# A change to a kernel

A Trainium2 kernel in raw Bass. Each change is traced through the code before it is run; then its result is given, and at the end why.

## The inputs

From the reference program:

~~~python
kernel_name = 'mk_conv_preact_d1_conv_nchw2048_r4_e35d4c'
_drawn_inputs = setup_inputs
def setup_inputs(seed: int=0):
    np.random.seed(seed)
    _w = jnp.asarray
    def _rec_inputs():
        import jax
        import jax.numpy as jnp
        _gk = jax.random.key(seed)
        x = -0.0004039 + 1 * jax.random.normal(jax.random.fold_in(_gk, 1), (4, 512, 32, 48), jnp.float32)
        return x
    x = _rec_inputs()
    def _L0_conv_setup():
        import jax, jax.numpy as jnp
        import numpy as np
        key = jax.random.key(seed)
        k1, k2, k3 = jax.random.split(key, 3)
        N, C, H, W = (4, 512, 32, 48)
        feature = jax.random.normal(k1, (N, C, H, W), dtype=jnp.float32)
        conv_w = jax.random.normal(k2, (C, C, 1, 9), dtype=jnp.float32) * 0.01
        conv_b = jax.random.normal(k3, (C,), dtype=jnp.float32) * 0.01
        prelu_a = jnp.asarray(0.25, dtype=jnp.float32)
        return {'feature': feature, 'conv_w': conv_w, 'conv_b': conv_b, 'prelu_a': prelu_a}
    _L0_conv_all = _L0_conv_setup()
    _L0_conv_in = {k: v for k, v in _L0_conv_all.items() if k in ('conv_w', 'conv_b', 'prelu_a')}
    del _L0_conv_all
    return {'x': x, 'L0_conv_conv_w': _L0_conv_in['conv_w'], 'L0_conv_conv_b': _L0_conv_in['conv_b'], 'L0_conv_prelu_a': _L0_conv_in['prelu_a']}
def setup_inputs(seed=0):
    import zlib
    import numpy as np
    out = dict(_drawn_inputs(seed))
    spreads = {}
    factors = {'L0_conv_conv_b': 8.0}
    for name, (base, spread) in spreads.items():
        noise = np.random.default_rng([zlib.crc32(name.encode()), seed]).standard_normal(out[name].shape)
        drawn = base * np.exp(spread * noise) if base else spread * noise
        out[name] = jnp.asarray(drawn.astype(out[name].dtype))
    for name, factor in factors.items():
        out[name] = (out[name] * factor).astype(out[name].dtype)
    return out
~~~

## The kernel

This version passes the check below.

~~~python
from contextlib import ExitStack
import concourse.bass as bass
from concourse import mybir
ALU = mybir.AluOpType
ACT = mybir.ActivationFunctionType
F32 = mybir.dt.float32
P = 128
GROUP = 16
EPS = 1e-5
UNITS = [(0, 0), (0, 1), (0, 2), (0, 3), (1, 0), (1, 1), (1, 2), (2, 0), (3, 0),
         (2, 1), (3, 1), (2, 2), (3, 2), (1, 3), (2, 3), (3, 3)]
FIRST = [[(0, 0)],
         [(0, 1), (1, 0), (0, 2), (0, 3), (2, 0), (1, 1),
          (3, 0), (2, 1), (3, 1), (1, 2), (2, 2), (3, 2), (1, 3), (2, 3), (3, 3)]]
ORDER = [("part", 0), ("whole", 0), ("part", 1), ("part", 2), ("whole", 1), ("whole", 2), ("part", 3), ("whole", 3)]
PIECES = {13: [16, 32], 14: [16, 16, 16], 15: [16, 16, 16]}
BY_ACT = {**{b: (0, 32) for b in range(0, 12, 2)}, 1: (0, 16), 12: (0, 16), 14: (0, 16), 15: (0, 16)}
LAST_ORDER = [(what, o) for o in range(4) for what in ("part", "whole")]
BATCHES = [(0, 0, 4), (1, 0, 4), (2, 0, 4), (3, 0, 3), (3, 3, 4)]
KEEP_UP = {(9, 0): 6, (13, 1): 3, (14, 1): 4, (15, 1): 1}
SPREAD = [16, 16, 16, 32, 64]
EARLY = 8
CHUNK = 4
APART = 3
OWN = 3
LATER = 10
AHEAD = 2
PER_STEP = [3, 3, 3, 3, 4, 3, 3]
def scan_program(nc, x, w, par, out):
    KT, N, _, W, H = x.shape
    COLS = N * H
    FEAT = KT * COLS
    C = KT * P
    FWD = W - 1
    STEPS = 2 * FWD
    NBLK = KT * N
    BLK = W * H
    UNIT = 16
    FULL = UNIT * H
    LAST = len(BATCHES) - 1
    assert KT == 4 and N == 4 and W == 48 and FEAT == FULL
    with ExitStack() as ctx:
        def sb(name, shape):
            return ctx.enter_context(nc.sbuf_tensor(name, shape, F32))
        def sem(name):
            return ctx.enter_context(nc.semaphore(name))
        xin = sb("xin", [P, KT, N, W, H])
        state = sb("state", [P, W, KT, COLS])
        w_t = sb("w_t", [P, KT, C])
        above = sb("above", [P, 2, KT, COLS])
        below = sb("below", [P, 2, KT, COLS])
        same_group = sb("same_group", [P, P])
        params = sb("params", [P, KT + 1])
        centre = sb("centre", [P, P])
        negative = sb("negative", [P, KT + 1])
        minus_half = sb("minus_half", [P, N])
        eps = sb("eps", [P, 1])
        bstat = sb("bstat", [P, NBLK, 10, 3])
        chan = sb("chan", [P, KT, N, 2])
        dev2 = sb("dev2", [P, KT, N])
        shift = sb("shift", [P, 1])
        off = sb("off", [P, 1])
        off2 = sb("off2", [P, 1])
        goff2 = sb("goff2", [P, 1])
        var_eps = sb("var_eps", [P, KT, N])
        mean = sb("mean", [P, KT, N])
        rstd = sb("rstd", [P, KT, N])
        psum = ctx.enter_context(nc.psum_tensor("psum", [P, 8, FULL], F32))
        idle = psum[:, 3, 0:P]
        def spread(t, bank, at):
            k, n0, n1 = BATCHES[t]
            size = (n1 - n0) * SPREAD[t]
            return psum[:, bank, at:at + 2 * size].rearrange("p (v n r) -> p v n r", v=2, n=n1 - n0)
        def gsums(t):
            return spread(t, 7 if t == LAST else 6, 0)
        def gmean(t):
            return gsums(t)[:, 0]
        def gvar(t):
            return gsums(t)[:, 1]
        def gdev(t):
            return spread(t, 4, P)[:, 0]
        gshift = spread(LAST, 5, 0)[:, 0]
        goff = spread(LAST, 5, 0)[:, 1]
        def pieces(b):
            return PIECES.get(b, [W])
        x_loaded = [[sem(f"x_loaded{b}_{i}") for i in range(len(pieces(b)))] for b in range(NBLK)]
        w_loaded = [sem(f"w_loaded{k}") for k in range(KT)]
        params_loaded = sem("params_loaded")
        negated = sem("negated")
        counts_step = sem("counts_step")
        counts_set = sem("counts_set")
        group_step = sem("group_step")
        group_made = sem("group_made")
        act_step = sem("act_step")
        act_stats = sem("act_stats")
        stats_done = sem("stats_done")
        chan_done = sem("chan_done")
        dev_done = sem("dev_done")
        centre_step = sem("centre_step")
        centre_made = sem("centre_made")
        dev2_done = sem("dev2_done")
        gshift_done = sem("gshift_done")
        shift_kept = sem("shift_kept")
        off_done = sem("off_done")
        off2_done = sem("off2_done")
        goff_done = sem("goff_done")
        goff2_done = sem("goff2_done")
        gvar_done = sem("gvar_done")
        var_done = sem("var_done")
        last_var_done = sem("last_var_done")
        mean_kept = sem("mean_kept")
        rstd_done = sem("rstd_done")
        centred = sem("centred")
        early_done = sem("early_done")
        own_centred = sem("own_centred")
        first_done = sem("first_done")
        norm_done = sem("norm_done")
        tile_done = sem("tile_done")
        above_done = sem("above_done")
        below_done = sem("below_done")
        part_done = sem("part_done")
        state_ready = sem("state_ready")
        out_ready = sem("out_ready")
        input_added = sem("input_added")
        early_stored = sem("early_stored")
        stored = sem("stored")
        SROW, XROW = W * FEAT, NBLK * BLK
        def reg(eng, value, low, high):
            return value if isinstance(value, int) else eng.snap(value, min_val=low, max_val=high)
        def ready(eng, ap):
            eng.lower_ap(ap)
            return ap
        def state_tile(eng, step, o):
            return bass.AP(state, reg(eng, step * FEAT + o * COLS, 0, SROW - COLS), [[SROW, P], [1, COLS]])
        def state_step(eng, step):
            return bass.AP(state, reg(eng, step * FEAT, 0, SROW - FEAT), [[SROW, P], [H, NBLK], [1, H]])
        def xin_step(eng, step):
            return bass.AP(xin, reg(eng, step * H, 0, BLK - H), [[XROW, P], [BLK, NBLK], [1, H]])
        def source(j, forward):
            return j if forward else j * -1 + STEPS
        def target(j, forward):
            return j + 1 if forward else j * -1 + (STEPS - 1)
        def loop(eng, first, last, body):
            n = (last - first) // 2
            if n > 1:
                with eng.Fori(0, n) as turn:
                    for u in range(2):
                        body(turn * 2 + (first + u), (first + u) % 2)
                first += 2 * n
            for j in range(first, last):
                body(j, j % 2)
        def units(b):
            found = []
            begin = 0
            mine = BY_ACT.get(b, (0, 0))
            for i, size in enumerate(pieces(b)):
                w0 = begin
                begin += size
                while w0 < begin:
                    by_act = w0 == mine[0] and mine[1] > 0
                    w1 = mine[1] if by_act else w0 + UNIT
                    assert w1 <= begin
                    found.append((w0, w1, i, by_act))
                    w0 = w1
            return found
        def record(b, i):
            return sum(1 if by_act else 2 for _, _, _, by_act in units(b)[:i])
        def x_part(b, w0, w1):
            return xin[:, b // N, b % N, w0:w1, :].rearrange("p w h -> p (w h)")
        act_blocks = sorted(BY_ACT)
        free = {step: state[:, W - step, :, :] for step in range(1, APART + 1)}
        block = ctx.enter_context(nc.Block())
        @block.sync
        def _(sp):
            for b in range(NBLK):
                w0 = 0
                for i, size in enumerate(pieces(b)):
                    sp.dma_start(xin[:, b // N, b % N, w0:w0 + size, :],
                                 x[b // N, b % N, :, w0:w0 + size, :]).then_inc(x_loaded[b][i], 16)
                    w0 += size
            for k in range(KT):
                sp.dma_start(w_t[:, k, :], w[k * P:(k + 1) * P, :]).then_inc(w_loaded[k], 16)
            for i in range(FWD):
                step = W - 1 - i
                sp.wait_ge(out_ready, i + 1)
                sp.dma_start(out[step], free[step] if step in free else state[:, step, :, :]).then_inc(
                    early_stored if i < APART else stored, 16)
            sp.wait_ge(state_ready, 4 * (STEPS - 1) + KT - 1)
            sp.dma_start(out[0, :, 0:KT - 1, :], state[:, 0, 0:KT - 1, :]).then_inc(stored, 16)
            sp.wait_ge(state_ready, 4 * STEPS)
            sp.dma_start(out[0, :, KT - 1, :], state[:, 0, KT - 1, :]).then_inc(stored, 16)
            sp.wait_ge(early_stored, 16 * APART)
            sp.wait_ge(stored, 16 * (FWD - APART + 2))
        @block.tensor
        def _(pe):
            def spread_over(t, values):
                k, n0, n1 = BATCHES[t]
                return values[:, k, n0:n1].unsqueeze(2).to_broadcast([P, n1 - n0, SPREAD[t]])
            def group_deviations(t):
                pe.wait_ge(chan_done, t + 1)
                nc.tensor.matmul(gdev(t), centre[:, :], spread_over(t, chan[:, :, :, 0]),
                                 start=True, stop=True).then_inc(dev_done, 1)
            def group_sums(t):
                k, n0, n1 = BATCHES[t]
                if 0 < t < LAST:
                    pe.wait_ge(var_done, t)
                both = chan[:, k, n0:n1, :].rearrange("p n v -> p v n").unsqueeze(3)
                nc.tensor.matmul(gsums(t), same_group[:, :], both.to_broadcast([P, 2, n1 - n0, SPREAD[t]]),
                                 start=True, stop=False)
            def group_variances(t):
                pe.wait_ge(dev2_done, t + 1)
                nc.tensor.matmul(gvar(t), same_group[:, :], spread_over(t, dev2),
                                 start=False, stop=True).then_inc(gvar_done, 1)
            def last_shift():
                pe.wait_ge(act_step, len(act_blocks))
                first = bstat[:, NBLK - 1, 0, 1:2]
                nc.tensor.matmul(gshift, same_group[:, :], first.unsqueeze(2).to_broadcast([P, 1, SPREAD[LAST]]),
                                 start=True, stop=True).then_inc(gshift_done, 1)
            def last_sums():
                def alike(values):
                    return values.unsqueeze(2).to_broadcast([P, 1, SPREAD[LAST]])
                pe.wait_ge(chan_done, LAST + 1)
                nc.tensor.matmul(gvar(LAST), same_group[:, :], spread_over(LAST, chan[:, :, :, 1]),
                                 start=True, stop=False)
                pe.wait_ge(off_done, 1)
                nc.tensor.matmul(goff, same_group[:, :], alike(off[:, :]), start=True, stop=True).then_inc(goff_done, 1)
                pe.wait_ge(off2_done, 1)
                nc.tensor.matmul(gvar(LAST), same_group[:, :], alike(off2[:, :]),
                                 start=False, stop=True).then_inc(gvar_done, 1)
            def keep_up(b, i):
                pe.wait_ge(x_loaded[b][i], 16)
                with pe.Fori(0, KEEP_UP[b, i]):
                    for _ in range(2):
                        nc.tensor.matmul(idle, same_group[:, :], same_group[:, :], start=True, stop=True)
            def first_units(units):
                for k, o in units:
                    if o == 0:
                        pe.wait_ge(w_loaded[k], 16)
                        if k < KT - 1:
                            pe.wait_ge(early_done, k * (EARLY // CHUNK) + 1)
                        else:
                            pe.wait_ge(first_done, 1)
                    mm = nc.tensor.matmul(psum[:, o, 0:COLS], w_t[:, k, o * P:(o + 1) * P], state[:, 0, k, :],
                                          start=k == 0, stop=k == KT - 1)
                    if k == KT - 1:
                        mm.then_inc(tile_done, 1)
            pe.wait_ge(group_made, 1)
            pe.wait_ge(centre_made, 1)
            for t in range(2):
                group_deviations(t)
                group_sums(t)
                group_variances(t)
            keep_up(9, 0)
            group_deviations(2)
            group_sums(2)
            group_variances(2)
            keep_up(13, 1)
            keep_up(14, 1)
            group_deviations(3)
            group_sums(3)
            last_shift()
            keep_up(15, 1)
            group_variances(3)
            first_units(FIRST[0])
            last_sums()
            first_units(FIRST[1])
            def slot(forward):
                def body(j, par):
                    xs = [ready(pe, state_tile(pe, source(j, forward), k)) for k in range(KT)]
                    before = [reg(pe, j * 4 + (k - 3), 1, 4 * STEPS) for k in range(KT)]
                    seen = set()
                    for k, o in UNITS:
                        if k not in seen:
                            seen.add(k)
                            pe.wait_ge(state_ready, before[k])
                        mm = nc.tensor.matmul(psum[:, 4 * par + o, 0:COLS], w_t[:, k, o * P:(o + 1) * P],
                                              xs[k], start=k == 0, stop=k == 3)
                        if k == 3:
                            mm.then_inc(tile_done, 1)
                return body
            loop(pe, 1, FWD, slot(True))
            loop(pe, FWD, STEPS, slot(False))
        @block.scalar
        def _(act):
            act.dma_start(params[:, :], par[:, :]).then_inc(params_loaded, 16)
            act.wait_ge(counts_set, 4)
            junk = state[:, W - 2:W, :, :].rearrange("p w k c -> p (w k c)")
            def unit_stats(nth):
                b = act_blocks[nth]
                i, (w0, w1, piece, _) = next((i, u) for i, u in enumerate(units(b)) if u[3])
                rec = bstat[:, b, record(b, i), :]
                size = (w1 - w0) * H
                act.wait_ge(x_loaded[b][piece], 16)
                nc.scalar.activation(junk[:, 0:size], x_part(b, w0, w1), ACT.Identity, scale=1.0 / size,
                                     accum_out=rec[:, 1:2]).then_inc(act_step, 1)
                act.wait_ge(act_step, nth + 1)
                nc.scalar.activation(junk[:, 0:size], x_part(b, w0, w1), ACT.Square, scale=-1.0, bias=rec[:, 1:2],
                                     accum_out=rec[:, 2:3]).then_inc(act_stats, 1)
                act.wait_ge(act_stats, nth + 1)
            def square_deviations(t):
                k, n0, n1 = BATCHES[t]
                act.wait_ge(dev_done, t + 1)
                nc.scalar.activation(dev2[:, k, n0:n1], gdev(t)[:, :, 0], ACT.Square).then_inc(dev2_done, 1)
            def group_values(t):
                k, n0, n1 = BATCHES[t]
                act.wait_ge(gvar_done, t + 1)
                nc.scalar.activation(var_eps[:, k, n0:n1], gvar(t)[:, :, 0], ACT.Identity,
                                     bias=eps[:, 0:1]).then_inc(var_done, 1)
                nc.scalar.activation(mean[:, k, n0:n1], gmean(t)[:, :, 0], ACT.Identity).then_inc(mean_kept, 1)
            unit_stats(0)
            act.wait_ge(params_loaded, 16)
            nc.scalar.mul(negative[:, :], params[:, :], -1.0).then_inc(negated, 1)
            unit_stats(1)
            unit_stats(2)
            unit_stats(3)
            square_deviations(0)
            group_values(0)
            unit_stats(4)
            unit_stats(5)
            square_deviations(1)
            group_values(1)
            unit_stats(6)
            unit_stats(7)
            square_deviations(2)
            group_values(2)
            unit_stats(8)
            unit_stats(9)
            square_deviations(3)
            act.wait_ge(gshift_done, 1)
            nc.scalar.activation(shift[:, :], gshift[:, :, 0], ACT.Identity).then_inc(shift_kept, 1)
            group_values(3)
            act.wait_ge(negated, 1)
            def body(j, par):
                nth = [reg(act, j * 4 + (o + 1), 1, 4 * STEPS) for o in range(KT)]
                for o in range(KT):
                    act.wait_ge(tile_done, nth[o])
                    z = psum[:, 4 * par + o, 0:COLS]
                    nc.scalar.activation(above[:, par, o, :], z, ACT.Relu, bias=params[:, o:o + 1],
                                         scale=1.0).then_inc(above_done, 1)
                    nc.scalar.activation(below[:, par, o, :], z, ACT.Relu, bias=negative[:, o:o + 1],
                                         scale=-1.0).then_inc(below_done, 1)
            loop(act, 0, STEPS, body)
        @block.vector
        def _(dve):
            def unit_stats(b, i):
                w0, w1, piece, _ = units(b)[i]
                dve.wait_ge(x_loaded[b][piece], 16)
                return nc.vector.bn_stats(bstat[:, b, record(b, i):record(b, i) + 2, :].rearrange("p r v -> p (r v)"),
                                          x_part(b, w0, w1))
            def block_stats(b):
                for i, u in enumerate(units(b)):
                    if not u[3]:
                        last = unit_stats(b, i)
                last.then_inc(stats_done, 1)
            def channel_stats(b):
                dve.wait_ge(stats_done, b + 1)
                if b in act_blocks:
                    dve.wait_ge(act_stats, act_blocks.index(b) + 1)
                used = record(b, len(units(b)))
                return nc.vector.bn_aggr(chan[:, b // N, b % N, :],
                                         bstat[:, b, 0:used, :].rearrange("p r v -> p (r v)"))
            def normalise(n, k, w0, w1):
                return nc.vector.tensor_scalar(
                    state[:, w0:w1, k, n * H:(n + 1) * H], xin[:, k, n, w0:w1, :],
                    mean[:, k, n:n + 1], rstd[:, k, n:n + 1], ALU.subtract, ALU.mult)
            dve.wait_ge(counts_set, 4)
            for b in range(NBLK - 2):
                block_stats(b)
                if b % N != 0:
                    channel_stats(b - 1)
                if b % N == N - 1:
                    channel_stats(b).then_inc(chan_done, 1)
            b = NBLK - 1
            unit_stats(b - 1, 1)
            channel_stats(b - 2)
            unit_stats(b - 1, 2).then_inc(stats_done, 1)
            channel_stats(b - 1).then_inc(chan_done, 1)
            unit_stats(b, 1)
            unit_stats(b, 2).then_inc(stats_done, 1)
            channel_stats(b).then_inc(chan_done, 1)
            k, n = KT - 1, N - 1
            dve.wait_ge(shift_kept, 1)
            dve.wait_ge(chan_done, LAST + 1)
            nc.vector.tensor_scalar(off[:, :], chan[:, k, n:N, 0], shift[:, :], None,
                                    ALU.subtract).then_inc(off_done, 1)
            dve.wait_ge(off_done, 1)
            nc.vector.tensor_scalar(off2[:, :], off[:, :], off[:, :], None, ALU.mult).then_inc(off2_done, 1)
            dve.wait_ge(goff_done, 1)
            nc.vector.tensor_scalar(goff2[:, :], goff[:, :, 0], goff[:, :, 0], None,
                                    ALU.mult).then_inc(goff2_done, 1)
            dve.wait_ge(gvar_done, LAST + 1)
            dve.wait_ge(goff2_done, 1)
            nc.vector.tensor_scalar(var_eps[:, k, n:N], gvar(LAST)[:, :, 0], goff2[:, :], EPS,
                                    ALU.subtract, ALU.add).then_inc(last_var_done, 1)
            nc.vector.tensor_scalar(mean[:, k, n:N], goff[:, :, 0], shift[:, :], None,
                                    ALU.add).then_inc(mean_kept, 1)
            def alike(values, w0, w1):
                return values[:, k, :].unsqueeze(1).unsqueeze(3).to_broadcast([P, w1 - w0, N, H])
            def own(w0, w1):
                return state[:, w0:w1, k, :].rearrange("p w (n h) -> p w n h", n=N)
            def own_subtract(w0, w1):
                nc.vector.tensor_tensor(own(w0, w1), xin[:, k, :, w0:w1, :].rearrange("p n w h -> p w n h"),
                                        alike(mean, w0, w1), ALU.subtract).then_inc(own_centred, 1)
            def own_multiply(w0, w1):
                return nc.vector.tensor_tensor(own(w0, w1), own(w0, w1), alike(rstd, w0, w1), ALU.mult)
            dve.wait_ge(mean_kept, LAST + 1)
            own_subtract(0, 1)
            dve.wait_ge(own_centred, 1)
            dve.wait_ge(rstd_done, LAST + 1)
            own_multiply(0, 1).then_inc(first_done, 1)
            own_subtract(1, OWN)
            dve.wait_ge(own_centred, 2)
            own_multiply(1, OWN)
            def slot(forward, order=ORDER):
                def body(j, par):
                    sts = [ready(dve, state_tile(dve, target(j, forward), o)) for o in range(KT)]
                    nth = [reg(dve, j * 4 + (o + 1), 1, 4 * STEPS) for o in range(KT)]
                    def part(o):
                        dve.wait_ge(above_done, nth[o])
                        nc.vector.tensor_tensor(sts[o], above[:, par, o, :], sts[o], ALU.add).then_inc(part_done, 1)
                    def whole(o):
                        dve.wait_ge(part_done, nth[o])
                        dve.wait_ge(below_done, nth[o])
                        nc.vector.scalar_tensor_tensor(sts[o], below[:, par, o, :], negative[:, KT:KT + 1], sts[o],
                                                       ALU.mult, ALU.add).then_inc(state_ready, 1)
                    for what, o in order:
                        (part if what == "part" else whole)(o)
                return body
            later = [(n, KT - 1, OWN, EARLY) for n in range(N)]
            later += [(n, KT - 2, CHUNK, EARLY) for n in range(N)]
            OWNED = len(later)
            later += [(n, k, w0, w0 + LATER) for w0 in range(EARLY, W, LATER) for k in range(KT) for n in range(N)]
            assert (W - EARLY) % LATER == 0
            done = [AHEAD]
            for j in range(len(later)):
                if done[-1] < len(later):
                    done.append(done[-1] + (PER_STEP[j] if j < len(PER_STEP) else 2))
            beside = len(done) - 1
            def normalise_more(first, last):
                for q, (n, k, w0, w1) in enumerate(later[first:last]):
                    ins = normalise(n, k, w0, w1)
                    if first + q in (N - 1, OWNED - 1) or first + q >= OWNED and (first + q + 1 - OWNED) % NBLK == 0:
                        ins.then_inc(norm_done, 1)
            normalise_more(0, AHEAD)
            dve.wait_ge(first_done, 1)
            dve.wait_ge(early_done, (KT - 2) * (EARLY // CHUNK) + 1)
            dve.wait_ge(negated, 1)
            for j in range(beside):
                if j + 1 == OWN:
                    assert done[j] >= N, "normalised too late"
                    dve.wait_ge(norm_done, 1)
                if j + 1 == CHUNK:
                    assert done[j] >= OWNED, "normalised too late"
                    dve.wait_ge(norm_done, 2)
                if j + 1 >= EARLY and (j + 1 - EARLY) % LATER == 0:
                    chunks = 1 + (j + 1 - EARLY) // LATER
                    assert done[j] >= OWNED + chunks * NBLK, "normalised too late"
                    dve.wait_ge(norm_done, 2 + chunks)
                slot(True)(j, j % 2)
                normalise_more(done[j], done[j + 1])
            dve.wait_ge(norm_done, 2 + (len(later) - OWNED) // NBLK)
            loop(dve, beside, FWD, slot(True))
            def add_input(step):
                place = ready(dve, state_step(dve, step))
                return nc.vector.tensor_tensor(place, place, ready(dve, xin_step(dve, step)), ALU.add)
            def slot_out(j, par):
                slot(False)(j, par)
                add_input(source(j, False)).then_inc(out_ready, 1)
            def add_apart(step):
                nc.vector.tensor_tensor(free[step].rearrange("p k (n h) -> p (k n) h", n=N), state_step(dve, step),
                                        xin_step(dve, step), ALU.add).then_inc(out_ready, 1)
            add_input(0).then_inc(input_added, 1)
            dve.wait_ge(input_added, 1)
            loop(dve, FWD, STEPS - APART, slot_out)
            dve.wait_ge(early_stored, 16 * APART)
            dve.wait_ge(state_ready, 4 * (STEPS - APART))
            add_apart(APART)
            for j in range(STEPS - APART, STEPS - 1):
                slot(False)(j, j % 2)
                dve.wait_ge(state_ready, 4 * (j + 1))
                add_apart(target(j, False))
            slot(False, LAST_ORDER)(STEPS - 1, (STEPS - 1) % 2)
        @block.gpsimd
        def _(pool):
            nc.gpsimd.memset(bstat[:, :, :, :], float(FULL)).then_inc(counts_step, 1)
            pool.wait_ge(counts_step, 1)
            nc.gpsimd.memset(bstat[:, 0:12:2, 0, 0:1], float(2 * FULL)).then_inc(counts_set, 2)
            nc.gpsimd.memset(minus_half[:, :], -0.5).then_inc(counts_set, 1)
            nc.gpsimd.memset(eps[:, :], EPS).then_inc(counts_set, 1)
            groups = same_group[:, :].rearrange("p (a b) -> p a b", b=GROUP)
            nc.gpsimd.memset(same_group[:, :], 1.0 / GROUP).then_inc(group_step, 1)
            pool.wait_ge(group_step, 1)
            nc.gpsimd.affine_select(out=groups, in_=groups, compare_op=ALU.is_ge, fill=0.0, base=0,
                                    pattern=[[-GROUP, P // GROUP], [0, GROUP]],
                                    channel_multiplier=1).then_inc(group_step, 1)
            pool.wait_ge(group_step, 2)
            nc.gpsimd.affine_select(out=groups, in_=groups, compare_op=ALU.is_ge, fill=0.0, base=GROUP - 1,
                                    pattern=[[GROUP, P // GROUP], [0, GROUP]],
                                    channel_multiplier=-1).then_inc(group_made, 1)
            pool.wait_ge(group_made, 1)
            nc.gpsimd.tensor_scalar(centre[:, :], same_group[:, :], -1.0, None, ALU.mult).then_inc(centre_step, 1)
            pool.wait_ge(centre_step, 1)
            nc.gpsimd.affine_select(out=centre[:, :], in_=centre[:, :], compare_op=ALU.not_equal,
                                    fill=1.0 - 1.0 / GROUP, base=0, pattern=[[-1, P]],
                                    channel_multiplier=1).then_inc(centre_made, 1)
            pool.wait_ge(counts_set, 4)
            def scale(t):
                k, n0, n1 = BATCHES[t]
                pool.wait_ge(*((last_var_done, 1) if t == LAST else (var_done, t + 1)))
                nc.gpsimd.tensor_tensor(rstd[:, k, n0:n1], var_eps[:, k, n0:n1], minus_half[:, n0:n1],
                                        ALU.pow).then_inc(rstd_done, 1)
            def early(values, k, w0, w1):
                return values[:, k, :].unsqueeze(1).unsqueeze(3).to_broadcast([P, w1 - w0, N, H])
            def place(k, w0, w1):
                return state[:, w0:w1, k, :].rearrange("p w (n h) -> p w n h", n=N)
            def subtract(k, w0, w1):
                nc.gpsimd.tensor_tensor(place(k, w0, w1), xin[:, k, :, w0:w1, :].rearrange("p n w h -> p w n h"),
                                        early(mean, k, w0, w1), ALU.subtract).then_inc(centred, 1)
            def multiply(k, w0, w1, nth):
                pool.wait_ge(centred, nth)
                nc.gpsimd.tensor_tensor(place(k, w0, w1), place(k, w0, w1), early(rstd, k, w0, w1),
                                        ALU.mult).then_inc(early_done, 1)
            nth = 0
            for t in range(KT - 1):
                scale(t)
                pool.wait_ge(mean_kept, t + 1)
                pool.wait_ge(rstd_done, t + 1)
                for w0 in range(0, EARLY if t < KT - 2 else CHUNK, CHUNK):
                    subtract(t, w0, w0 + CHUNK)
                    nth += 1
                    multiply(t, w0, w0 + CHUNK, nth)
            scale(LAST - 1)
            scale(LAST)
def kernel(**inputs):
    import numpy as np
    import concourse.bacc as bacc
    from concourse.bass_utils import run_bass_kernel_spmd
    x = np.asarray(inputs["x"])
    N, C, H, W = x.shape
    KT = C // P
    taps = np.asarray(inputs["L0_conv_conv_w"])
    bias = np.asarray(inputs["L0_conv_conv_b"]).reshape(KT, P).T
    slope = np.broadcast_to(np.asarray(inputs["L0_conv_prelu_a"]).reshape(1, 1), (P, 1))
    arrays = {
        "in_x": x.reshape(N, KT, P, H, W).transpose(1, 0, 2, 4, 3),
        "in_w": taps[:, :, 0, taps.shape[3] // 2].T,
        "in_par": np.concatenate([bias, slope], axis=1),
    }
    arrays = {name: np.ascontiguousarray(a) for name, a in arrays.items()}
    nc = bacc.Bacc("TRN2", target_bir_lowering=False, num_devices=1, dynamic_dma_scratch_size=1024)
    aps = [nc.dram_tensor(name, a.shape, mybir.dt.from_np(a.dtype), kind="ExternalInput").ap()
           for name, a in arrays.items()]
    out = nc.dram_tensor("out_y", (W, P, KT, N * H), F32, kind="ExternalOutput").ap()
    scan_program(nc, *aps, out)
    r = run_bass_kernel_spmd(nc, [arrays], core_ids=[0])
    y = r.results[0]["out_y"].reshape(W, P, KT, N, H)
    return np.ascontiguousarray(y.transpose(3, 2, 1, 4, 0).reshape(N, C, H, W))
~~~

## The check

Each version is built for the chip and then run in the instruction-level simulator with its race detector on. The run must end, and the outputs must be finite and agree with the reference within bounds. A version can fail by a data race, a semaphore race, a deadlock, NaN or inf, wrong values, a read of memory that it has not written, or a refusal by the build. The simulator fills memory that was never written with NaN and refuses most reads of bytes that still belong to an earlier tile.

## Change 1, to the kernel above

~~~diff
--- before.py
+++ after.py
@@ -9,23 +9,21 @@
 EPS = 1e-5
 UNITS = [(0, 0), (0, 1), (0, 2), (0, 3), (1, 0), (1, 1), (1, 2), (2, 0), (3, 0),
          (2, 1), (3, 1), (2, 2), (3, 2), (1, 3), (2, 3), (3, 3)]
-FIRST = [[(0, 0)],
-         [(0, 1), (1, 0), (0, 2), (0, 3), (2, 0), (1, 1),
-          (3, 0), (2, 1), (3, 1), (1, 2), (2, 2), (3, 2), (1, 3), (2, 3), (3, 3)]]
+FIRST = [UNITS[:1], UNITS[1:]]
 ORDER = [("part", 0), ("whole", 0), ("part", 1), ("part", 2), ("whole", 1), ("whole", 2), ("part", 3), ("whole", 3)]
 PIECES = {13: [16, 32], 14: [16, 16, 16], 15: [16, 16, 16]}
 BY_ACT = {**{b: (0, 32) for b in range(0, 12, 2)}, 1: (0, 16), 12: (0, 16), 14: (0, 16), 15: (0, 16)}
 LAST_ORDER = [(what, o) for o in range(4) for what in ("part", "whole")]
 BATCHES = [(0, 0, 4), (1, 0, 4), (2, 0, 4), (3, 0, 3), (3, 3, 4)]
-KEEP_UP = {(9, 0): 6, (13, 1): 3, (14, 1): 4, (15, 1): 1}
+KEEP_UP = {(9, 0): 6, (13, 1): 3, (14, 1): 3, (15, 1): 2}
 SPREAD = [16, 16, 16, 32, 64]
 EARLY = 8
 CHUNK = 4
 APART = 3
 OWN = 3
 LATER = 10
-AHEAD = 2
-PER_STEP = [3, 3, 3, 3, 4, 3, 3]
+AHEAD = 1
+PER_STEP = [3, 3, 4, 3, 4, 3, 3]
 def scan_program(nc, x, w, par, out):
     KT, N, _, W, H = x.shape
     COLS = N * H
@@ -58,9 +56,9 @@
         bstat = sb("bstat", [P, NBLK, 10, 3])
         chan = sb("chan", [P, KT, N, 2])
         dev2 = sb("dev2", [P, KT, N])
-        shift = sb("shift", [P, 1])
-        off = sb("off", [P, 1])
+        minus_shift = sb("minus_shift", [P, 1])
         off2 = sb("off2", [P, 1])
+        zero_eps = sb("zero_eps", [P, 2])
         goff2 = sb("goff2", [P, 1])
         var_eps = sb("var_eps", [P, KT, N])
         mean = sb("mean", [P, KT, N])
@@ -80,7 +78,7 @@
         def gdev(t):
             return spread(t, 4, P)[:, 0]
         gshift = spread(LAST, 5, 0)[:, 0]
-        goff = spread(LAST, 5, 0)[:, 1]
+        goffs2 = spread(LAST, 5, 0)[:, 1]
         def pieces(b):
             return PIECES.get(b, [W])
         x_loaded = [[sem(f"x_loaded{b}_{i}") for i in range(len(pieces(b)))] for b in range(NBLK)]
@@ -101,9 +99,8 @@
         dev2_done = sem("dev2_done")
         gshift_done = sem("gshift_done")
         shift_kept = sem("shift_kept")
-        off_done = sem("off_done")
+        gmean_done = sem("gmean_done")
         off2_done = sem("off2_done")
-        goff_done = sem("goff_done")
         goff2_done = sem("goff2_done")
         gvar_done = sem("gvar_done")
         var_done = sem("var_done")
@@ -196,6 +193,10 @@
             def spread_over(t, values):
                 k, n0, n1 = BATCHES[t]
                 return values[:, k, n0:n1].unsqueeze(2).to_broadcast([P, n1 - n0, SPREAD[t]])
+            def means_and_variances(t):
+                k, n0, n1 = BATCHES[t]
+                both = chan[:, k, n0:n1, :].rearrange("p n v -> p v n").unsqueeze(3)
+                return both.to_broadcast([P, 2, n1 - n0, SPREAD[t]])
             def group_deviations(t):
                 pe.wait_ge(chan_done, t + 1)
                 nc.tensor.matmul(gdev(t), centre[:, :], spread_over(t, chan[:, :, :, 0]),
@@ -204,9 +205,7 @@
                 k, n0, n1 = BATCHES[t]
                 if 0 < t < LAST:
                     pe.wait_ge(var_done, t)
-                both = chan[:, k, n0:n1, :].rearrange("p n v -> p v n").unsqueeze(3)
-                nc.tensor.matmul(gsums(t), same_group[:, :], both.to_broadcast([P, 2, n1 - n0, SPREAD[t]]),
-                                 start=True, stop=False)
+                return nc.tensor.matmul(gsums(t), same_group[:, :], means_and_variances(t), start=t < LAST, stop=t == LAST)
             def group_variances(t):
                 pe.wait_ge(dev2_done, t + 1)
                 nc.tensor.matmul(gvar(t), same_group[:, :], spread_over(t, dev2),
@@ -216,17 +215,16 @@
                 first = bstat[:, NBLK - 1, 0, 1:2]
                 nc.tensor.matmul(gshift, same_group[:, :], first.unsqueeze(2).to_broadcast([P, 1, SPREAD[LAST]]),
                                  start=True, stop=True).then_inc(gshift_done, 1)
+            def last_begin():
+                pe.wait_ge(counts_set, 6)
+                begin = zero_eps[:, :].unsqueeze(2).unsqueeze(3).to_broadcast([P, 2, 1, SPREAD[LAST]])
+                nc.tensor.matmul(gsums(LAST), same_group[:, :], begin, start=True, stop=False)
             def last_sums():
-                def alike(values):
-                    return values.unsqueeze(2).to_broadcast([P, 1, SPREAD[LAST]])
                 pe.wait_ge(chan_done, LAST + 1)
-                nc.tensor.matmul(gvar(LAST), same_group[:, :], spread_over(LAST, chan[:, :, :, 1]),
-                                 start=True, stop=False)
-                pe.wait_ge(off_done, 1)
-                nc.tensor.matmul(goff, same_group[:, :], alike(off[:, :]), start=True, stop=True).then_inc(goff_done, 1)
+                group_sums(LAST).then_inc(gmean_done, 1)
                 pe.wait_ge(off2_done, 1)
-                nc.tensor.matmul(gvar(LAST), same_group[:, :], alike(off2[:, :]),
-                                 start=False, stop=True).then_inc(gvar_done, 1)
+                nc.tensor.matmul(goffs2, same_group[:, :], off2[:, :].unsqueeze(2).to_broadcast([P, 1, SPREAD[LAST]]),
+                                 start=True, stop=True).then_inc(gvar_done, 1)
             def keep_up(b, i):
                 pe.wait_ge(x_loaded[b][i], 16)
                 with pe.Fori(0, KEEP_UP[b, i]):
@@ -259,8 +257,9 @@
             group_deviations(3)
             group_sums(3)
             last_shift()
+            last_begin()
+            group_variances(3)
             keep_up(15, 1)
-            group_variances(3)
             first_units(FIRST[0])
             last_sums()
             first_units(FIRST[1])
@@ -283,20 +282,26 @@
         @block.scalar
         def _(act):
             act.dma_start(params[:, :], par[:, :]).then_inc(params_loaded, 16)
-            act.wait_ge(counts_set, 4)
+            act.wait_ge(counts_set, 6)
             junk = state[:, W - 2:W, :, :].rearrange("p w k c -> p (w k c)")
-            def unit_stats(nth):
+            def act_unit(nth):
                 b = act_blocks[nth]
                 i, (w0, w1, piece, _) = next((i, u) for i, u in enumerate(units(b)) if u[3])
-                rec = bstat[:, b, record(b, i), :]
-                size = (w1 - w0) * H
-                act.wait_ge(x_loaded[b][piece], 16)
-                nc.scalar.activation(junk[:, 0:size], x_part(b, w0, w1), ACT.Identity, scale=1.0 / size,
+                return bstat[:, b, record(b, i), :], x_part(b, w0, w1), (w1 - w0) * H, x_loaded[b][piece]
+            def unit_mean(nth):
+                rec, part, size, loaded = act_unit(nth)
+                act.wait_ge(loaded, 16)
+                nc.scalar.activation(junk[:, 0:size], part, ACT.Identity, scale=1.0 / size,
                                      accum_out=rec[:, 1:2]).then_inc(act_step, 1)
+            def unit_squares(nth):
+                rec, part, size, _ = act_unit(nth)
                 act.wait_ge(act_step, nth + 1)
-                nc.scalar.activation(junk[:, 0:size], x_part(b, w0, w1), ACT.Square, scale=-1.0, bias=rec[:, 1:2],
+                nc.scalar.activation(junk[:, 0:size], part, ACT.Square, scale=-1.0, bias=rec[:, 1:2],
                                      accum_out=rec[:, 2:3]).then_inc(act_stats, 1)
                 act.wait_ge(act_stats, nth + 1)
+            def unit_stats(nth):
+                unit_mean(nth)
+                unit_squares(nth)
             def square_deviations(t):
                 k, n0, n1 = BATCHES[t]
                 act.wait_ge(dev_done, t + 1)
@@ -324,11 +329,19 @@
             square_deviations(2)
             group_values(2)
             unit_stats(8)
-            unit_stats(9)
+            unit_mean(9)
             square_deviations(3)
+            unit_squares(9)
+            group_values(3)
             act.wait_ge(gshift_done, 1)
-            nc.scalar.activation(shift[:, :], gshift[:, :, 0], ACT.Identity).then_inc(shift_kept, 1)
-            group_values(3)
+            nc.scalar.activation(minus_shift[:, :], gshift[:, :, 0], ACT.Identity, scale=-1.0).then_inc(shift_kept, 1)
+            act.wait_ge(shift_kept, 1)
+            act.wait_ge(chan_done, LAST + 1)
+            nc.scalar.activation(off2[:, :], chan[:, KT - 1, N - 1:N, 0], ACT.Square,
+                                 bias=minus_shift[:, :]).then_inc(off2_done, 1)
+            act.wait_ge(gmean_done, 1)
+            nc.scalar.activation(goff2[:, :], gmean(LAST)[:, :, 0], ACT.Square,
+                                 bias=minus_shift[:, :]).then_inc(goff2_done, 1)
             act.wait_ge(negated, 1)
             def body(j, par):
                 nth = [reg(act, j * 4 + (o + 1), 1, 4 * STEPS) for o in range(KT)]
@@ -363,7 +376,7 @@
                 return nc.vector.tensor_scalar(
                     state[:, w0:w1, k, n * H:(n + 1) * H], xin[:, k, n, w0:w1, :],
                     mean[:, k, n:n + 1], rstd[:, k, n:n + 1], ALU.subtract, ALU.mult)
-            dve.wait_ge(counts_set, 4)
+            dve.wait_ge(counts_set, 6)
             for b in range(NBLK - 2):
                 block_stats(b)
                 if b % N != 0:
@@ -379,21 +392,13 @@
             unit_stats(b, 2).then_inc(stats_done, 1)
             channel_stats(b).then_inc(chan_done, 1)
             k, n = KT - 1, N - 1
-            dve.wait_ge(shift_kept, 1)
-            dve.wait_ge(chan_done, LAST + 1)
-            nc.vector.tensor_scalar(off[:, :], chan[:, k, n:N, 0], shift[:, :], None,
-                                    ALU.subtract).then_inc(off_done, 1)
-            dve.wait_ge(off_done, 1)
-            nc.vector.tensor_scalar(off2[:, :], off[:, :], off[:, :], None, ALU.mult).then_inc(off2_done, 1)
-            dve.wait_ge(goff_done, 1)
-            nc.vector.tensor_scalar(goff2[:, :], goff[:, :, 0], goff[:, :, 0], None,
-                                    ALU.mult).then_inc(goff2_done, 1)
+            dve.wait_ge(gmean_done, 1)
+            nc.vector.tensor_scalar(mean[:, k, n:N], gmean(LAST)[:, :, 0], 1.0, None,
+                                    ALU.mult).then_inc(mean_kept, 1)
             dve.wait_ge(gvar_done, LAST + 1)
             dve.wait_ge(goff2_done, 1)
-            nc.vector.tensor_scalar(var_eps[:, k, n:N], gvar(LAST)[:, :, 0], goff2[:, :], EPS,
+            nc.vector.tensor_scalar(var_eps[:, k, n:N], gvar(LAST)[:, :, 0], goff2[:, :], goffs2[:, :, 0],
                                     ALU.subtract, ALU.add).then_inc(last_var_done, 1)
-            nc.vector.tensor_scalar(mean[:, k, n:N], goff[:, :, 0], shift[:, :], None,
-                                    ALU.add).then_inc(mean_kept, 1)
             def alike(values, w0, w1):
                 return values[:, k, :].unsqueeze(1).unsqueeze(3).to_broadcast([P, w1 - w0, N, H])
             def own(w0, w1):
@@ -405,10 +410,10 @@
                 return nc.vector.tensor_tensor(own(w0, w1), own(w0, w1), alike(rstd, w0, w1), ALU.mult)
             dve.wait_ge(mean_kept, LAST + 1)
             own_subtract(0, 1)
+            own_subtract(1, OWN)
             dve.wait_ge(own_centred, 1)
             dve.wait_ge(rstd_done, LAST + 1)
             own_multiply(0, 1).then_inc(first_done, 1)
-            own_subtract(1, OWN)
             dve.wait_ge(own_centred, 2)
             own_multiply(1, OWN)
             def slot(forward, order=ORDER):
@@ -487,6 +492,8 @@
             nc.gpsimd.memset(bstat[:, 0:12:2, 0, 0:1], float(2 * FULL)).then_inc(counts_set, 2)
             nc.gpsimd.memset(minus_half[:, :], -0.5).then_inc(counts_set, 1)
             nc.gpsimd.memset(eps[:, :], EPS).then_inc(counts_set, 1)
+            nc.gpsimd.memset(zero_eps[:, 0:1], 0.0).then_inc(counts_set, 1)
+            nc.gpsimd.memset(zero_eps[:, 1:2], EPS).then_inc(counts_set, 1)
             groups = same_group[:, :].rearrange("p (a b) -> p a b", b=GROUP)
             nc.gpsimd.memset(same_group[:, :], 1.0 / GROUP).then_inc(group_step, 1)
             pool.wait_ge(group_step, 1)
@@ -503,7 +510,7 @@
             nc.gpsimd.affine_select(out=centre[:, :], in_=centre[:, :], compare_op=ALU.not_equal,
                                     fill=1.0 - 1.0 / GROUP, base=0, pattern=[[-1, P]],
                                     channel_multiplier=1).then_inc(centre_made, 1)
-            pool.wait_ge(counts_set, 4)
+            pool.wait_ge(counts_set, 6)
             def scale(t):
                 k, n0, n1 = BATCHES[t]
                 pool.wait_ge(*((last_var_done, 1) if t == LAST else (var_done, t + 1)))
~~~

### Trace

1. Hunks in order.
- `FIRST` is now `UNITS[:1]`, `UNITS[1:]`. `KEEP_UP`, `AHEAD` and `PER_STEP` get new numbers.
- `shift` and `off` go; `minus_shift` [P,1] and `zero_eps` [P,2] arrive. The second half of the last batch's spread in bank 5 is renamed `goffs2`.
- Semaphores `off_done` and `goff_done` go, and `gmean_done` arrives.
- PE: `group_sums` serves LAST with `start=t < LAST`. `last_begin` writes bank 7. `last_sums` writes banks 7 and 5. `group_variances(3)` moves ahead of `keep_up(15, 1)`.
- ACT: the unit statistics are split, unit 9 is interleaved with batch 3, and off2 and goff2 move here.
- DVE: mean comes before var_eps, var_eps has a new second scalar, and `own_subtract(1, OWN)` moves earlier.
- Pool: two memsets are added, and the `counts_set` waits become 6.

2. Is the new unit order complete, with its waits first? UNITS has sixteen pairs. Every o meets k=0,1,2,3 in that order: o=0 at positions 0, 4, 7, 8, and o=3 at 3, 13, 14, 15. (1,0) precedes (1,1), (2,0) precedes (2,1), and (3,0) precedes the other k=3 units, so the waits under `if o == 0` cover them. Their values are early_done 1, 3, 5 and first_done 1. Pool makes 2+2+1=5 early increments. `tile_done` rises in order o=0,1,2,3.

3. Do the normalisation asserts hold? `later` has 4+4+64=72 entries. `done` is 1, 4, 7, 11, 14, 18, 21, 24, 26 and so on.
- At j=2, 7>=4. At j=3, 11>=8. At j=7, 24>=24, exactly enough.
- At j=17, 44>=40. At j=27, 64>=56.
- done[31]=72, so beside=31. The wait after that loop is 2+64/16=6, and `norm_done` is raised at entries 3, 7, 23, 39, 55 and 71, six times.

Trip 0 updates state[1], which `own` and Pool filled. Trip 2 updates state[3], covered by entries 0..3 with `norm_done` 1.

4. `counts_set`: 2+1+1+1+1=6. PE, ACT, DVE and Pool all wait for 6, so no partial count can satisfy a wait. Both columns of `zero_eps` are written before `pe.wait_ge(counts_set, 6)` lets PE read them.

5. Shapes of the last batch. n=1 and SPREAD=64, so `gsums(LAST)` is [P,2,1,64], bank 7 columns 0..127. `zero_eps` becomes [P,2,1,64], and `means_and_variances(4)` has the same shape. `goffs2` is [P,1,64] in bank 5 columns 64..127, and its `[:, :, 0]` is [P,1]. All fit one bank.

6. Does the accumulation in bank 7 survive? `last_begin` starts with start=True and leaves 0 in the mean half and EPS in the variance half, since each group's sixteen weights of 1/16 sum to 1. The PE work before `group_sums(LAST)` writes bank 6 (`group_variances(3)`), bank 3 (`keep_up`) and bank 0 (`FIRST[0]`). The Trainium skill's PSUM page says `first_mm` clears only its own bank on the quadrants it writes. Bank 7's bits therefore stay set, and start=False adds. The open group in bank 6 is likewise untouched by banks 5 and 7.

7. Are the values right? `minus_shift` = -gshift. off2 = (channel mean - shift)^2, and `goffs2` is its group mean. goff2 = (gmean - shift)^2. DVE computes gvar - goff2 + goffs2, where gvar already carries EPS. That is mean variance plus mean squared offset minus squared mean offset plus EPS, the intended quantity. The mean is gmean times 1.0. The cancellation keeps the shifted form.

8. Operand rules. The var_eps instruction has one PSUM tensor, one SBUF scalar and one PSUM scalar, all fp32. Pointer scalars do not count toward the single PSUM tensor input, and the two share a dtype. ACT Square takes a [P,1] SBUF bias and fp32 input. No instruction writes a narrow dtype to PSUM.

9. Is there a cycle around batch 3?
- `group_deviations(3)` needs chan_done 4, which needs act_stats 9 from unit 8.
- ACT then does `unit_mean(9)`, which depends only on a load and brings act_step to 10.
- `square_deviations(3)` needs dev_done 4, already issued by PE before `last_shift`.
- PE gets act_step 10, then dev2_done 4, and emits gvar_done 4.
- ACT finishes `unit_squares(9)` without PE, then takes gvar_done 4.
- DVE's last `channel_stats` needs act_stats 10, and chan_done becomes 5.

PE then meets chan_done 5, ACT produces off2, PE produces `goffs2` with gvar_done 5, DVE gets goff2_done, Pool makes rstd_done 5, and first_done releases (3,0). No wait loops back.

10. Could unit 9's split lose data? Between its two activations ACT writes only `dev2`. `act.wait_ge(act_step, nth + 1)` orders the bias read and the second junk write. PE's shift reads only the mean column.

11. `mean_kept` has increments from ACT (four) and DVE (one). Can DVE's meet Pool's wait for 3? DVE waits gmean_done, which PE raises after dev2_done 4. ACT produces that after `group_values(2)` on its strict FIFO, so ACT's three come first. DVE's own wait for 5 needs every increment.

12. Bank reuse. PE writes `goffs2` in bank 5 after off2_done, and off2 follows ACT's `shift_kept` wait, so gshift has been read. Reuse of bank 6 for the last batch is avoided by bank 7. ACT's batch-3 reads precede mean_kept 5. Trip 1 of the convolution enters banks 4..7 only after state_ready 1, which DVE raises after the mean_kept, gvar_done and goff2_done waits.

13. Two readers of bank 7. ACT does `act.wait_ge(gmean_done, 1)` and reads gmean(LAST) for goff2. DVE does `dve.wait_ge(gmean_done, 1)` and reads the same columns for `mean`. Is either ordered before the other? No: goff2_done is awaited by DVE only after the mean instruction. They can overlap as soon as gmean_done rises. The PSUM page says that even two engines reading one bank and quadrant collide on silicon. Both accesses are reads, so no byte depends on their order; a detector comparing writes with other accesses finds nothing, while one counting bank conflicts between readers reports it. The printed lines do not settle which one runs. This remains open.

14. DVE's later read of gvar in bank 7 waits goff2_done, so ACT has left it. The early `own_subtract(1, OWN)` writes state[1:3] for k=3, apart from `own(0, 1)`. `own_centred` 1 and 2 then order the multiplies on one in-order engine. The xin blocks were covered by the unit statistics and the act_stats 10 wait.

15. Weighing. Arithmetic, counts, bank lifetimes and progress all close. The riskiest new access is the start=False matmul into bank 7, closed by `start=True, stop=False` in `last_begin`. The only residue is the unordered read pair of step 13, a hazard on the chip that would be reported as a data race if reader pairs count. With no write involved, a pass is more likely than that report.

Verdict before the run: it passes the check (chance of passing: 66 in 100).

### Result

The version failed with a data race.

~~~text
PsumBankConflict: PSUM bank conflict (core 0): Activation READ(psum) and the earlier DVE READ(psum) both use PSUM bank 7, partitions 0-31, and nothing orders them: the earlier instruction is DVE instruction #49 and engine Activation is only synchronized with DVE instructions through #48.
Prior Instruction I-787 : DVE TensorScalarPtr wait:S[gmean_done]>=1 out=[dt.float32@mean_set+15:[[16, 128], [1, 1]]] in=[dt.float32@psum_set+3584:[[4096, 128], [64, 1]], 1] op0=AluOpType.mult reverse0=False op1=AluOpType.bypass reverse1=False apply_transpose=False is_tensor_scalar_addr=False is_scalar_tensor_tensor=False is_tensor_tensor_scan=False negate_second_output=False  update:S[mean_kept]++1
Current Instruction I-620 : ACT Activation wait:S[gmean_done]>=1 out=[dt.float32@goff2_set:[[1, 128], [1, 1]]] in=[dt.float32@psum_set+3584:[[4096, 128], [64, 1]], dt.float32@minus_shift_set:[[1, 128], [1, 1]], 1, 0] func=ActivationFunctionType.Square  update:S[goff2_done]++1
~~~

## Trying a fix

Step 13 found this: I-787, DVE instruction #49, is the `mean` read and I-620 ACT's `goff2` read, both in bank 7 behind only `gmean_done`. A repair can order the readers; `goff2_done` already exists, so waiting for it before `mean` suffices.

~~~diff
--- before.py
+++ after.py
@@ -394,8 +394,8 @@
             k, n = KT - 1, N - 1
             dve.wait_ge(gmean_done, 1)
+            dve.wait_ge(goff2_done, 1)
             nc.vector.tensor_scalar(mean[:, k, n:N], gmean(LAST)[:, :, 0], 1.0, None,
                                     ALU.mult).then_inc(mean_kept, 1)
             dve.wait_ge(gvar_done, LAST + 1)
-            dve.wait_ge(goff2_done, 1)
             nc.vector.tensor_scalar(var_eps[:, k, n:N], gvar(LAST)[:, :, 0], goff2[:, :], goffs2[:, :, 0],
                                     ALU.subtract, ALU.add).then_inc(last_var_done, 1)
~~~

ACT's read completes before `goff2_done` rises, so both DVE reads of bank 7 follow it. ACT needs only `gmean_done` and earlier results there, so no wait cycle forms, and no count changes. Bank 5 is ordered through `shift_kept`, `off2_done` and `gvar_done`. The remaining risk is a fault hidden behind the first, such as the values of the accumulated bank 7 or the shared `mean_kept`; both recount cleanly, so a pass is likely. Chance of passing: 90 in 100.

The patched version passed the check.

The run confirms that putting DVE's wait on `goff2_done` before the `mean` read clears the bank 7 report, and no second fault showed; the patched version was not run on a chip. The patch cures the fault. It gives up the overlap of the two reads: `mean`, and so `own_subtract(0, 1)`, now come after ACT's `goff2` activation. All else in the change stays.

## Why change 1 failed

The deciding rule stands in the message and on the Trainium skill's PSUM page: two engines must not use one bank and quadrant together, reads against reads included. In the kernel before the change, DVE alone read bank 7 until the convolution steps. The mean came from `goff` in bank 5, where ACT's read preceded DVE's through `shift_kept`.

The page measured ScalarE-read with VectorE-read collisions on trn2, with error 1004 and mostly wrong data, so a chip run is exposed whenever the two reads overlap. This kernel on a chip: not run.

The trace in hindsight. Step 13 found the exact pair and both waits, then declined to decide: "The printed lines do not settle which one runs." It treated a detector that ignores reader pairs as possible. The PSUM page that it cited includes reads against reads, with measurements. With no order between the two reads, that was enough to predict a failure, which the check reported as a data race. Step 15 then made "With no write involved" a reason for passing, which the page contradicts: a colliding read can return wrong data, so step 13's "no byte depends on their order" is also false on the chip.

Recounted, the deciding parts of these steps hold: 72 entries and `beside` 31 in step 3, six `counts_set` increments in step 4, the bank 7 accumulation in step 6, and the absence of a cycle in step 9. The trace named no second fault, and the patched version showed none.

To carry over. When a change moves a PSUM read to another engine or lets one semaphore release two engines, check each pair of accesses to that bank and quadrant for an order, reads against reads included; an order that begins only after one of the reads does not cover it.
